# Two-layer perceiver: cross-attention, self-attention, selected feed-forward, routed experts

A Trainium2 kernel in raw Bass, and a series of changes to it. Each change is traced through the code, then its result is given.

Each cross-attention layer projects keys and values from the context, splits keys and queries into three bfloat16 parts, and takes 16 head pairs (8 per batch entry) through a score pass for the maximum, a second score pass for the exponentials, and a value product. TensorE writes all products into eight shared PSUM banks; ScalarE and VectorE read them out, and Pool builds the low key parts and the negated-maximum rows. The key parts are stored to `kscr` in HBM and loaded back by DMA into four `kpair` buffers, with the first layer's first pair taking a shorter path through `kfirst`. TensorE reads a flag to choose between a masked and an unmasked first layer. All ordering between engines and DMA comes from counted semaphores such as `k_staged`, `v_copied`, `max_done` and `k_stored0`.

## The kernel

This version passes the check below. Parts that the changes do not touch are left out, as marked.

~~~python
from contextlib import ExitStack
import numpy as np
import concourse.bass as bass
from concourse import mybir
F32 = mybir.dt.float32
BF16 = mybir.dt.bfloat16
U16 = mybir.dt.uint16
U32 = mybir.dt.uint32
I32 = mybir.dt.int32
ALU = mybir.AluOpType
ACT = mybir.ActivationFunctionType
AX = mybir.AxisListType
P = 128
B = 2
H = 16
HD = P // H
SK = 2048
NP = H // 2
NN = NP * B
KB = SK // P
PARTS = 3
SLOTS = [(0, 0), (0, 1), (0, 2), (1, 0), (1, 1), (2, 0)]
K_TIMES = [sum(kp == part for kp, _ in SLOTS) for part in range(PARTS)]
K_LOADS = 2 * PARTS
K_BASE = [sum(K_TIMES[:part]) * HD for part in range(PARTS)]
HR = len(SLOTS) * HD
HOFF = 64
VW = HD + 1
VP = 32
Q_BANK = (0, 1, 4, 5)
WARM = 36
EARLY_BANK = ((2, 3, 6, 7), (2, 3, 2, 3))
V_BANK = ((2, 3, 6, 2, 4, 5, 7, 4), (7, 6, 7, 6, 4, 5, 7, 4))
V_EARLY = (4, 4)
K_LATE = (1, 4)
U = 4
E = 16
FB = E * 64 // P
FB1 = FB + 1
GROUPS = 4
SCALE = float(HD) ** -0.5
BIG = 3.0e38
BIGHALF = 2.0e38
EPS = 1e-5
ROUTED_SCALE = 2.5
PK_A = dict(x=0, wk0=256, ident=384, wq0=512, wv0=640, wo0=768)
PK_A1_W = 512
PK_A_W = 896
PK_B = dict(wk1=0, wv1=128, wq1=256, wo1=384, w_oT=512, w_uv=640, w_uk=704, aq=768, ak=896, av=1024,
            aoT=1152, router=1280, hsel=1296, qsel=1300, sel_o=1304, bq=1322, bk=1323,
            fill=1324, nfill=1325, upper=1326)
PK_B_W = 1454
PK_C = dict(w_dq=0, w_uqT=128, w_dkv=256)
PK_C_W = 384
PK_R = dict(u=0, logits=8, bo1=16, bv=144, bout=272, ebias=400, ones=416)
PK_R_W = 544
PK_M = dict(gate=0, up=1152, down=2304)
PK_M_W = 3456
K1_BANK = (0, 1, 2, 3)
S_BANK = ((4, 5, 6, 7), (0, 1, 2, 3))
PV_BANK = (4, 0)
BACK_BANK = (5, 1)
SUF_BANK = 6
def perceiver_kernel(nc, packA, packB, packC, packR, packM, ffnW, ffnb, mask, ctxT, selq_d, rep_d, cm_d, out):
    with ExitStack() as ctx:
        def sb(name, shape, dt=F32):
            return ctx.enter_context(nc.sbuf_tensor(name, shape, dt))
        sems = {}
        def S(name):
            if name not in sems:
                sems[name] = ctx.enter_context(nc.semaphore(name))
            return sems[name]
        bank = ctx.enter_context(nc.psum_tensor("bank", [P, 8, 512], F32))
        kfirst = nc.dram_tensor("k_first_rows", (2 * HD, PARTS, SK), BF16, kind="Internal").ap()
        kscr = nc.dram_tensor("k_scratch", (2, B, PARTS, H, HD, SK), BF16, kind="Internal").ap()
        wA = sb("wA", [P, PK_A_W])
        wB = sb("wB", [P, PK_B_W])
        wC = sb("wC", [64, PK_C_W])
        wR = sb("wR", [1, PK_R_W])
        wM = sb("wM", [P, PK_M_W])
        ctxT_s = sb("ctxT_s", [P, B * SK])
        mask_s = sb("mask_s", [P, B, SK])
        selq = sb("selq", [P, 2 * PARTS * P], BF16)
        rep = sb("rep", [PARTS * E, FB * P], BF16)
        ident_b = sb("ident_b", [P, P], BF16)
        cm = sb("cm", [P, 2, 4, P], BF16)
        kparts = sb("kparts", [P, PARTS, B * SK], BF16)
        k_rest = [sb(f"k_rest{i}", [P, 512]) for i in range(4)]
        v_all = [sb(f"v_all{l}", [P, B, KB, H, VW]) for l in range(2)]
        kpair = [sb(f"kpair{i}", [P, SK], BF16) for i in range(U)]
        q_rows = sb("q_rows", [P, NP, B * P], BF16)
        q_rest = sb("q_rest", [P, B * P])
        q_parts = sb("q_parts", [P, PARTS, B * P], BF16)
        q_exp = [sb(f"q_exp{i}", [P, P], BF16) for i in range(2)]
        mx = [sb(f"mx{i}", [P, 4, 2]) for i in range(2)]
# ... lines 96 to 159 left out
        comb_parts = sb("comb_parts", [P, B, PARTS, E], BF16)
        combT = sb("combT", [PARTS * E, B * P], BF16)
        f_t = s_sb[:, :, :].rearrange("p w n -> p (w n)")[:, 0:FB1 * 256].rearrange("p (f t) -> p f t", t=256)
        f_h = dead_v[:, 0:FB1 * 256].rearrange("p (f t) -> p f t", t=256)
        f_a = kpair[0][:, :].bitcast(F32)[:, 0:512].rearrange("p (i t) -> p i t", i=2)
        f_c = wide[:, 0:4, :].rearrange("p w (i t) -> p (w i) t", t=256)
        def A_(k, w=P):
            return wA[:, PK_A[k]:PK_A[k] + w]
        def B_(k, w=P):
            return wB[:, PK_B[k]:PK_B[k] + w]
        def C_(k):
            return wC[:, PK_C[k]:PK_C[k] + P]
        def R_(k, w=P):
            return wR[0:1, PK_R[k]:PK_R[k] + w]
# ... lines 174 to 176 left out
        WK = [A_("wk0"), B_("wk1")]
        WV = [A_("wv0"), B_("wv1")]
        WQ = [A_("wq0"), B_("wq1")]
        WO = [A_("wo0"), B_("wo1")]
        def heads_ps(b):
            return bank[:, 7 - b, 256:256 + H * 9].rearrange("p (h c) -> p h c", c=9)
        def s_max_of(b):
            v = s_neg[:, b, :].rearrange("p (j r) -> p j r", j=4)[:, :, 0:P]
            return v.rearrange("p j (g r) -> p g j r", r=32)[:, :, :, 0]
        def r_bank(k):
            return 2 if k % 2 else 7
        def k_bank(l, c):
            return K1_BANK[c] if l else 4 + c
        def load_head(eng, l, p, b, u, a):
            for kp in range(PARTS):
                times = K_TIMES[kp]
                row = a * HOFF + K_BASE[kp]
                src = kscr[l, b, kp, p * 2 + a:p * 2 + a + 1, :, :].rearrange("h d t -> (h d) t")
                src = src.unsqueeze(1).to_broadcast([HD, times, SK])
                eng.dma_start(kpair[u][row:row + times * HD, :], src).then_inc(S(f"k_loaded{u}"), 16)
        def first_head(eng, a):
            for kp in range(PARTS):
                times = K_TIMES[kp]
                row = a * HOFF + K_BASE[kp]
                src = kfirst[a * HD:(a + 1) * HD, kp, :].unsqueeze(1).to_broadcast([HD, times, SK])
                eng.dma_start(kpair[0][row:row + times * HD, :], src).then_inc(S("k_loaded0"), 16)
        block = ctx.enter_context(nc.Block())
        @block.sync
        def _(sp):
            sp.dma_start(wA[:, 0:PK_A1_W], packA[:, 0:PK_A1_W]).then_inc(S("in_A"), 16)
            sp.dma_start(ctxT_s[:, 0:1024], ctxT[:, 0:1024]).then_inc(S("in_ctx0"), 16)
            sp.dma_start(wA[:, PK_A1_W:PK_A_W], packA[:, PK_A1_W:PK_A_W]).then_inc(S("in_A2"), 16)
            sp.dma_start(ctxT_s[:, 1024:2048], ctxT[:, 1024:2048]).then_inc(S("in_ctx1"), 16)
            sp.dma_start(selq[:, :].bitcast(U16), selq_d).then_inc(S("in_selq"), 16)
            for c in range(2, 4):
                sp.dma_start(ctxT_s[:, c * 1024:(c + 1) * 1024], ctxT[:, c * 1024:(c + 1) * 1024]) \
                    .then_inc(S(f"in_ctx{c}"), 16)
            for b in range(B):
                sp.dma_start(mask_s[:, b, :], mask[b, 0, :, :]).then_inc(S(f"in_mask{b}"), 16)
            def store_k(l, b, half):
                sp.wait_ge(S("k_low"), 8 * l + 4 * b + 2 * half + 2)
                t = half * SK // 2
                for kp in range(PARTS):
                    sp.dma_start(kscr[l, b, kp, :, :, t:t + SK // 2],
                                 kparts[:, kp, b * SK + t:b * SK + t + SK // 2]).then_inc(S(f"k_stored{b}"), 16)
            def load_k(l, p, b, u):
                for a in range(2):
                    load_head(sp, l, p, b, u, a)
            def cross_k(l, n):
                if n % NP == (l == 0 and n < NP):
                    sp.wait_ge(S(f"k_stored{n // NP}"), 16 * 2 * PARTS * (l + 1))
                if l or n >= U:
                    sp.wait_ge(S("b_done"), 8 * (NN * l + n - U + 1))
                load_k(l, n % NP, n // NP, n % U)
            store_k(0, 0, 0)
            sp.wait_ge(S("k_low"), 4)
            sp.dma_start(kfirst, kparts[0:2 * HD, :, 0:SK]).then_inc(S("k_first"), 16)
            store_k(0, 0, 1)
            sp.wait_ge(S("k_first"), 16)
            sp.wait_ge(S("k_ones"), U)
            first_head(sp, 0)
            for n in range(1, 3):
                cross_k(0, n)
            sp.dma_start(wB[:, :], packB).then_inc(S("in_B"), 16)
            for n in range(3, 6):
                cross_k(0, n)
            for half in range(2):
                store_k(0, 1, half)
                cross_k(0, 6 + half)
            sp.dma_start(biases[:, :, :].rearrange("p k d -> p (k d)"),
                         packR[0:1, PK_R["bo1"]:PK_R["bo1"] + 3 * P].to_broadcast([P, 3 * P])).then_inc(S("in_bias"), 16)
            sp.dma_start(wC[:, :], packC).then_inc(S("in_C"), 16)
            for n in range(8, NN):
# ... lines 250 to 255 left out
            sp.dma_start(wsel[:, :], ffnW[bass.ds(idx, 1), :, :]).then_inc(S("in_sel"), 16)
            sp.dma_start(bsel[:, :], ffnb[bass.ds(idx, 1), :].to_broadcast([P, P])).then_inc(S("in_sel"), 16)
            for half in range(2):
                store_k(1, 0, half)
            for n in range(6):
                cross_k(1, n)
            for half in range(2):
                store_k(1, 1, half)
                cross_k(1, 6 + half)
            for n in range(8, NN):
                cross_k(1, n)
# ... lines 267 to 270 left out
        def _(pool):
            pool.memset(mhalf[:, :], -0.5).then_inc(S("mhalf"), 1)
            two_ones = float(np.array([0x3F80, 0x3F80], np.uint16).view(np.float32)[0])
            for i in range(U):
                pool.memset(kpair[i][:, :].bitcast(F32), two_ones).then_inc(S("k_ones"), 1)
            def norm(ph):
                pool.wait_ge(S(f"{ph}_var"), 1)
                pool.tensor_tensor(y0[:, :], ve[:, :], mhalf[:, :], ALU.pow).then_inc(S(f"{ph}_y0"), 1)
            def prep_k(l, c):
                pool.wait_ge(S("k_mid"), 4 * l + c + 1)
                cols = slice(c * 512, (c + 1) * 512)
                pool.tensor_tensor(kparts[:, 2, cols], k_rest[c][:, :], kparts[:, 1, cols], ALU.subtract) \
                    .then_inc(S("k_low"), 1)
            def split_k(l, i):
                cols = slice((4 + i) * 512, (5 + i) * 512)
                done = 3 * (4 * l + i)
                pool.wait_ge(S("k_staged"), 4 * l + i + 1)
                pool.wait_ge(S("k_low"), 8 * l + 4 + i)
                if l and i == 0:
                    pool.wait_ge(S("k_stored1"), 16 * 2 * PARTS)
                pool.tensor_copy(kparts[:, 0, cols], s_sb[:, i, :]).then_inc(S("k_pool"), 1)
                pool.wait_ge(S("k_pool"), done + 1)
                pool.tensor_tensor(k_rest[i][:, :], s_sb[:, i, :], kparts[:, 0, cols], ALU.subtract) \
                    .then_inc(S("k_pool"), 1)
                pool.wait_ge(S("k_pool"), done + 2)
                pool.tensor_copy(kparts[:, 1, cols], k_rest[i][:, :]).then_inc(S("k_pool"), 1)
                pool.wait_ge(S("k_pool"), done + 3)
                pool.tensor_tensor(kparts[:, 2, cols], k_rest[i][:, :], kparts[:, 1, cols], ALU.subtract) \
                    .then_inc(S("k_low"), 1)
            def cross(l):
                g0 = NN * l
                for i in range(4 - K_LATE[l]):
                    split_k(l, i)
                for n in range(NN):
                    g = g0 + n
                    m3 = m_rows[n % 2][:, :].rearrange("q (a r) -> q a r", a=2)
                    pool.wait_ge(S("neg_done"), g + 1)
                    if g >= 2:
                        pool.wait_ge(S("qe_rows"), g - 1)
                    pool.tensor_copy(m3[:, :, HR], negm[n % 2][:, :]).then_inc(S("m_high"), 1)
                    pool.wait_ge(S("m_high"), g + 1)
                    pool.tensor_tensor(m3[:, :, HR + 1], negm[n % 2][:, :], m3[:, :, HR], ALU.subtract) \
                        .then_inc(S("m_rows"), 1)
                    if n < K_LATE[l]:
                        split_k(l, 4 - K_LATE[l] + n)
            def self_attention(l):
                if l:
# ... lines 318 to 320 left out
                    bias = biases[:, 1, :].rearrange("p (h d) -> p h d", h=H).unsqueeze(1)
                    pool.tensor_tensor(v, v, bias.to_broadcast([P, B, H, HD]), ALU.add).then_inc(S("v_biased"), 1)
                pool.wait_ge(S("q_s"), l + 1)
                for b in range(B):
# ... lines 325 to 340 left out
            pool.wait_ge(S("v32_zero"), 1)
            pool.memset(v32[:, :, :, HD:HD + 1], 1.0).then_inc(S("v32_ones"), 1)
            norm("n1")
            self_attention(0)
# ... lines 345 to 355 left out
        def _(act):
            act.dma_start(wR[:, :], packR).then_inc(S("in_R"), 16)
            chain = [0]
            def link(ins):
                chain[0] += 1
                ins.then_inc(S("act_link"), 1)
                act.wait_ge(S("act_link"), chain[0])
            def copy(dst, src, scale=1.0):
                return act.activation(dst, src, ACT.Copy, scale=scale)
            def prep_k(l, c):
                act.wait_ge(S("k_proj"), 4 * l + c + 1)
                if l and c == 0:
                    act.wait_ge(S("k_stored0"), 16 * 2 * PARTS)
                copy(kparts[:, 0, c * 512:(c + 1) * 512], bank[:, k_bank(l, c), :]).then_inc(S("k_high"), 1)
            def stage_k(l, i):
                act.wait_ge(S("k_ramp"), 4 * l + i + 1)
                copy(s_sb[:, i, :], bank[:, EARLY_BANK[l][i], :]).then_inc(S("k_staged"), 1)
            def prep_v(l, c):
                act.wait_ge(S("v_proj"), 8 * l + c + 1)
                copy(v_all[l][:, c // 4, c % 4 * 4:c % 4 * 4 + 4, :, 0:HD],
                     bank[:, V_BANK[l][c], :].rearrange("p (k h d) -> p k h d", k=4, h=H)).then_inc(S("v_copied"), 1)
            def norm(ph):
                act.wait_ge(S(f"{ph}_xnTp"), 1)
                copy(xnT[:, :], bank[:, 0, 0:256]).then_inc(S(f"{ph}_xnT"), 1)
            def query(l):
                act.wait_ge(S("q_proj"), l + 1)
                copy(q_parts[:, 0, :], bank[:, 1, 0:256], SCALE).then_inc(S("q_high"), 1)
            def put_rows(l, k):
                act.wait_ge(S("q_placed"), l + 1)
                copy(q_rows[:, 2 * k:2 * k + 2, :], bank[:, Q_BANK[k], :].rearrange("p (i q) -> p i q", i=2)) \
                    .then_inc(S("q_rows"), 1)
            def cross(l):
                g0 = NN * l
                def put_qe(n):
                    act.wait_ge(S("qe_rows"), g0 + n + 1)
                    copy(q_exp[n % 2][:, :], bank[:, 6, 0:P]).then_inc(S("qe_put"), 1)
                def take_o(n):
                    act.wait_ge(S("pv_done"), 4 * (g0 + n + 1))
                    copy(o_sb[n % 2][:, :], bank[:, 7, 0:P]).then_inc(S("o_taken"), 1)
                def exp_unit(n, j):
                    act.wait_ge(S("b_done"), 8 * (g0 + n) + j + 1)
                    if j % 2 == 0 and 4 * (g0 + n) + j // 2 >= 2:
                        act.wait_ge(S("pv_done"), 4 * (g0 + n) + j // 2 - 1)
                    act.activation(probs[:, j % 4, :], bank[:, 4 + j % 2, :], ACT.Exp).then_inc(S("exp_done"), 1)
                k1_after = {(14, 7): 0, (15, 2): 1, (15, 4): 2, (15, 6): 3}
                if l:
                    for k in range(2):
                        put_rows(l, k)
                else:
                    act.wait_ge(S("gum_sum"), 1)
                    act.activation(gum[:, 33:34], gum[:, 32:33], ACT.Ln).then_inc(S("gum_lse"), 1)
                    act.wait_ge(S("gum_lse"), 1)
                    act.activation(gum[:, 62:63], gum[:, 33:34], ACT.Exp, scale=-1.0)
                for c in range(V_EARLY[l], 8):
                    prep_v(l, c)
                put_qe(0)
                for n in range(NN):
                    for j in range(8):
                        exp_unit(n, j)
                        if j == 1 and n:
                            take_o(n - 1)
                        if j == 5 and n + 1 < NN:
                            put_qe(n + 1)
                        if l == 0 and (n, j) in k1_after:
                            prep_k(1, k1_after[n, j])
                take_o(NN - 1)
                act.wait_ge(S("oT_p"), l + 1)
                copy(oT[:, :], bank[:, 0, 0:256]).then_inc(S("oT"), 1)
# ... lines 424 to 443 left out
                def exp_group(b, g):
                    act.wait_ge(S("st_done"), 8 * l + 4 * b + g + 1)
                    act.activation(s_sb[:, 4 * b + g, :], bank[:, S_BANK[b][g], :], ACT.Exp).then_inc(S("s_exp"), 1)
# ... lines 447 to 467 left out
            act.wait_ge(S("gum_shift"), 1)
            act.activation(gum[:, 24:32], gum[:, 16:24], ACT.Exp).then_inc(S("gum_exp"), 1)
            for c in range(3):
                prep_k(0, c)
            norm("n0")
            prep_k(0, 3)
            query(0)
            for i in range(4):
                stage_k(0, i)
            prep_v(0, 0)
            act.wait_ge(S("in_mask1"), 16)
            act.activation(probs[:, :, :].rearrange("p w n -> p (w n)"), mask_s[:, 1, :], ACT.Abs,
                           accum_out=flag_f[:, 1:2]).then_inc(S("mask1_sum"), 1)
            act.wait_ge(S("k_ones"), U)
            act.wait_ge(S("k_first"), 16)
            first_head(act, 1)
            for k in range(2):
                put_rows(0, k)
            for c in range(1, V_EARLY[0]):
                prep_v(0, c)
            cross(0)
            for c in range(2):
                prep_v(1, c)
            norm("n1")
            self_attention(0)
            for c in range(2, 4):
                prep_v(1, c)
            for i in range(2):
                stage_k(1, i)
            norm("n2")
# ... lines 498 to 514 left out
            act.wait_ge(S("combT_p"), 1)
            copy(combT[:, :], bank[0:PARTS * E, 2, 0:256]).then_inc(S("combT"), 1)
            for f in range(4, FB1):
                tanh(f)
# ... lines 519 to 523 left out
        def _(dve):
            chain = [0]
            def link(ins):
                chain[0] += 1
                ins.then_inc(S("dve_link"), 1)
                dve.wait_ge(S("dve_link"), chain[0])
            V = nc.vector
            for i in range(2):
                V.memset(m_rows[i][:, :], 0.0).then_inc(S("m_zero"), 1)
                V.memset(v_all[i][:, :, :, :, HD:VW], 1.0).then_inc(S("v_zero"), 1)
            V.memset(ones_sq[:, :], 1.0)
            V.memset(r_gs[:, :, :], -BIG)
# ... lines 536 to 549 left out
            def norm(ph, before=None, after=None):
                for b in range(B):
                    last = V.bn_stats(st[:, b, :], x[:, b, :])
                link(last)
                for b in range(B):
                    last = V.bn_aggr(mv[:, b, :], st[:, b, :])
                link(last)
                V.tensor_scalar(ve[:, :], mv[:, :, 1], EPS, None, ALU.add).then_inc(S(f"{ph}_var"), 1)
                if before:
                    before()
                dve.wait_ge(S(f"{ph}_y0"), 1)
                link(V.scalar_tensor_tensor(yt[:, :], y0[:, :], -0.5, y0[:, :], ALU.mult, ALU.mult))
                link(V.tensor_tensor(yt[:, :], ve[:, :], yt[:, :], ALU.mult))
                link(V.scalar_tensor_tensor(rstd[:, :], yt[:, :], 1.5, y0[:, :], ALU.add, ALU.mult))
                for b in range(B):
                    V.tensor_scalar(xn[:, b, :], x[:, b, :], mv[:, b, 0:1], rstd[:, b:b + 1],
                                    ALU.subtract, ALU.mult).then_inc(S(f"{ph}_xn"), 1)
                if after:
                    after()
            def prep_k(l, c):
                k = 4 * l + c
                cols = slice(c * 512, (c + 1) * 512)
                dve.wait_ge(S("k_high"), k + 1)
                V.tensor_tensor(k_rest[c][:, :], bank[:, k_bank(l, c), :], kparts[:, 0, cols], ALU.subtract) \
                    .then_inc(S("k_rest1"), 1)
                dve.wait_ge(S("k_rest1"), k + 1)
                V.tensor_copy(kparts[:, 1, cols], k_rest[c][:, :]).then_inc(S("k_mid"), 1)
            def query(l):
                dve.wait_ge(S("q_high"), l + 1)
                link(V.scalar_tensor_tensor(q_rest[:, :], bank[:, 1, 0:256], SCALE, q_parts[:, 0, :],
                                            ALU.mult, ALU.subtract))
                link(V.tensor_copy(q_parts[:, 1, :], q_rest[:, :]))
                V.tensor_tensor(q_parts[:, 2, :], q_rest[:, :], q_parts[:, 1, :], ALU.subtract) \
                    .then_inc(S("q_split"), 1)
            def choose():
                dve.wait_ge(S("gum_lse"), 1)
                link(V.tensor_scalar(gum[:, 36:44], gum[:, 16:24], gum[:, 33:34], None, ALU.subtract))
                dve.wait_ge(S("gum_ln"), 1)
                link(V.tensor_tensor(gum[:, 44:52], gum[:, 36:44], gum[:, 8:16], ALU.subtract))
                link(V.max(gum[:, 52:60], gum[:, 44:52]))
                V.max_index(gidx[:, :], gum[:, 52:60], gum[:, 44:52]).then_inc(S("idx"), 1)
            def put_rows(l, k):
                dve.wait_ge(S("q_placed"), l + 1)
                V.tensor_copy(q_rows[:, 2 * k:2 * k + 2, :],
                              bank[:, Q_BANK[k], :].rearrange("p (i q) -> p i q", i=2)).then_inc(S("q_rows2"), 1)
            def cross(l):
                g0 = NN * l
                def maxima(n, w):
                    dve.wait_ge(S("a_done"), 4 * (g0 + n) + w + 1)
                    V.tensor_reduce(mx[n % 2][:, w, :], bank[:, 2 * (w % 2):2 * (w % 2) + 2, :], AX.X, ALU.max) \
                        .then_inc(S("max_done"), 1)
                def negate(n):
                    dve.wait_ge(S("max_done"), 4 * (g0 + n + 1))
                    if g0 + n >= 2:
                        dve.wait_ge(S("m_rows"), g0 + n - 1)
                    V.tensor_reduce(negm[n % 2][:, :], mx[n % 2][:, :, :].rearrange("p w a -> p a w"), AX.X, ALU.max,
                                    negate=True).then_inc(S("neg_done"), 1)
                def divide():
                    dve.wait_ge(S("o_heads"), g0 + NN)
                    for b in range(B):
                        V.reciprocal(o_rec[:, b, :], heads_ps(b)[:, :, HD]).then_inc(S("o_rec"), 1)
                    for b in range(B):
                        dve.wait_ge(S("o_rec"), B * l + b + 1)
                        V.tensor_tensor(onorm[:, b, :].rearrange("p (h d) -> p h d", h=H), heads_ps(b)[:, :, 0:HD],
                                        o_rec[:, b, :].unsqueeze(2).to_broadcast([P, H, HD]), ALU.mult) \
                            .then_inc(S("o_div"), 1)
                if l:
                    for k in range(2, 4):
                        put_rows(l, k)
                for w in range(4):
                    maxima(0, w)
                negate(0)
                for w in range(2):
                    maxima(1, w)
                for n in range(NN):
                    if n + 1 < NN:
                        maxima(n + 1, 2)
                        maxima(n + 1, 3)
                    elif l == 0:
                        prep_k(1, 1)
                        prep_k(1, 2)
                    if n + 1 < NN:
                        negate(n + 1)
                    if l == 0 and n == 2:
                        choose()
                    if n + 2 < NN:
                        maxima(n + 2, 0)
                        maxima(n + 2, 1)
                    elif l == 0:
                        prep_k(1, 0 if n + 1 < NN else 3)
                divide()
                if l == 0:
                    fold(1)
                for b in range(B):
                    dve.wait_ge(S("o_out"), 2 * l + b + 1)
                    last = V.tensor_tensor(x[:, b, :], bank[:, 1 + b, 0:P], x[:, b, :], ALU.add)
                link(last)
            def self_attention(l, within=None):
                heads4 = B_("hsel", 4).unsqueeze(2).to_broadcast([P, 4, P])
                def expand_k(b):
                    dve.wait_ge(S("k_s"), l + 1)
                    V.tensor_tensor(kexp[:, b, :, :], k_s[:, b, :].unsqueeze(1).to_broadcast([P, 4, P]), heads4,
                                    ALU.mult).then_inc(S("kexp"), 1)
                def s_max(b):
                    dve.wait_ge(S("sa_done"), 2 * l + b + 1)
                    neg = s_max_of(b)
                    if l == 0 and b == 0:
                        dve.wait_ge(S("neg_zero"), 1)
                    for i in range(2):
# ... lines 659 to 665 left out
                def finish(b):
# ... lines 667 to 678 left out
                    link(V.reciprocal(s_rec[:, b, :], o[:, :, HD]))
                    V.tensor_tensor(att[:, b, :].rearrange("p (h d) -> p h d", h=H), o[:, :, 0:HD],
                                    s_rec[:, b, :].unsqueeze(2).to_broadcast([P, H, HD]), ALU.mult) \
                        .then_inc(S("att"), 1)
                for b in range(B):
# ... lines 684 to 703 left out
            def gum_sum():
                dve.wait_ge(S("gum_exp"), 1)
                V.tensor_reduce(gum[:, 32:33], gum[:, 24:32], AX.X, ALU.add).then_inc(S("gum_sum"), 1)
            dve.wait_ge(S("in_A"), 16)
            norm("n0", gum_sum)
            for c in range(4):
                prep_k(0, c)
            query(0)
            dve.wait_ge(S("in_mask0"), 16)
            V.tensor_scalar(s_sb[:, 4:8, :].rearrange("p w n -> p (w n)"), mask_s[:, 0, :], 0.0, None, ALU.not_equal,
                            ALU.add, accum_out=flag_f[:, 0:1])
            dve.wait_ge(S("mask1_sum"), 1)
            V.tensor_scalar(flag_f[:, 2:3], flag_f[:, 1:2], 0.0, None, ALU.not_equal).then_inc(S("flag_rows"), 1)
            dve.wait_ge(S("flag_sum"), 1)
            V.tensor_copy(flag_i[:, :], bank[0:1, 7, 0:1]).then_inc(S("flag"), 1)
            for k in range(2, 4):
                put_rows(0, k)
            cross(0)
            def add_bias(bias, ready):
                ready()
                link(V.tensor_tensor(x[:, :, :], x[:, :, :], bias.unsqueeze(1).to_broadcast([P, B, P]), ALU.add))
            def n1_before():
                fold(2)
            def n1_after():
                fold(3)
            norm("n1", n1_before, n1_after)
# ... lines 730 to 746 left out
            link(V.tensor_tensor(r_scb[:, :, :], r_sc[:, :, :],
                                 bank[:, 1, 64:64 + E].unsqueeze(1).to_broadcast([P, B, E]), ALU.add))
            g4 = r_scb[:, :, :].rearrange("p b (g k) -> p (b g) k", k=4)
            V.tensor_tensor(r_six[:, :, 0:3], g4[:, :, 0:3], g4[:, :, 1:4], ALU.add)
# ... lines 751 to 801 left out
        def _(pe):
            T = nc.tensor
            def mm(out_, lhsT, rhs, start=True, stop=True, **kw):
                return T.matmul(out_, lhsT=lhsT, rhs=rhs, start=start, stop=stop, **kw)
            def prep_k(l, c):
                if l == 0:
                    pe.wait_ge(S(f"in_ctx{c // 2}"), 16)
                mm(bank[:, k_bank(l, c), :], WK[l], ctxT_s[:, c * 512:(c + 1) * 512]).then_inc(S("k_proj"), 1)
            def early_k(l, i):
                if l == 0:
                    pe.wait_ge(S(f"in_ctx{2 + i // 2}"), 16)
                    if i >= 2:
                        pe.wait_ge(S("k_rest1"), i + 1)
                elif i >= 2:
                    pe.wait_ge(S("k_staged"), 4 + i - 1)
                mm(bank[:, EARLY_BANK[l][i], :], WK[l], ctxT_s[:, (4 + i) * 512:(5 + i) * 512]).then_inc(S("k_ramp"), 1)
            def v_tile(out_, l, t):
                return mm(out_, ctxT_s[:, t * P:(t + 1) * P], WV[l])
            def prep_v(l, c):
                used = [i for i in range(c) if V_BANK[l][i] == V_BANK[l][c]]
                if used:
                    pe.wait_ge(S("v_copied"), 8 * l + used[-1] + 1)
                for i in range(4):
                    last = v_tile(bank[:, V_BANK[l][c], i * P:(i + 1) * P], l, 4 * c + i)
                last.then_inc(S("v_proj"), 1)
# ... lines 827 to 831 left out
            def norm(ph):
                transpose_xn(ph)
                pe.wait_ge(S(f"{ph}_xnT"), 1)
            def query(l):
                mm(bank[:, 1, 0:256], WQ[l], xnT[:, :]).then_inc(S("q_proj"), 1)
            def place_q():
                for i in range(2):
                    for s in range(PARTS):
                        for g in range(4):
                            r = slice(32 * g, 32 * g + 32)
                            o = (i * PARTS + s) * P
                            last = mm(bank[:, Q_BANK[g], i * 256:(i + 1) * 256], selq[r, o:o + P],
                                      q_parts[r, s, :], start=(s == 0), stop=(s == PARTS - 1))
                last.then_inc(S("q_placed"), 1)
            def cross(l, masked):
                g0 = NN * l
                def put_exp(n):
                    pe.wait_ge(S("m_rows"), g0 + n + 1)
                    if g0 + n:
                        pe.wait_ge(S("qe_put"), g0 + n)
                    mm(bank[:, 6, 0:P], m_rows[n % 2][:, :], ident_b[:, :], stop=False)
                    mm(bank[:, 6, 0:P], ident_b[:, :], q_rows[:, n % NP, (n // NP) * P:(n // NP + 1) * P], start=False) \
                        .then_inc(S("qe_rows"), 1)
                def a_ready(n, w):
                    if w == 0:
                        pe.wait_ge(S(f"k_loaded{n % U}"), K_LOADS * 16 * ((g0 + n) // U + 1))
                    if 4 * (g0 + n) + w >= 2:
                        pe.wait_ge(S("max_done"), 4 * (g0 + n) + w - 1)
                def a_head(n, w, a):
                    rows, keys = slice(a * HOFF, (a + 1) * HOFF), slice(w * 512, (w + 1) * 512)
                    o = bank[:, 2 * (w % 2) + a, :]
                    last = mm(o, q_rows[rows, n % NP, (n // NP) * P:(n // NP + 1) * P], kpair[n % U][rows, keys],
                              stop=not masked)
                    if masked:
                        last = mm(o, ident, mask_s[:, n // NP, keys], start=False)
                    return last
                def b_unit(n, j):
                    k, a = j // 2, j % 2
                    rows = slice(a * HOFF, (a + 1) * HOFF)
                    if j == 0:
                        pe.wait_ge(S("qe_put"), g0 + n + 1)
                    if n == 0 and j < 2:
                        pe.wait_ge(S("v_copied"), 8 * (l + 1))
                    if 8 * (g0 + n) + j >= 2:
                        pe.wait_ge(S("exp_done"), 8 * (g0 + n) + j - 1)
                    for t in range(4):
                        c = 4 * k + t
                        o = bank[:, 4 + j % 2, t * P:(t + 1) * P]
                        last = mm(o, kpair[n % U][rows, c * P:(c + 1) * P], q_exp[n % 2][rows, :], stop=not masked)
                        if masked:
                            last = mm(o, mask_s[:, n // NP, c * P:(c + 1) * P], ident, start=False)
                    last.then_inc(S("b_done"), 1)
                def pv_group(n, k):
                    if k == 0 and g0 + n:
                        pe.wait_ge(S("o_taken"), g0 + n)
                    pe.wait_ge(S("exp_done"), 8 * (g0 + n) + 2 * k + 2)
                    for t in range(4):
                        for a in range(2):
                            row = (2 * a + t % 2) * 32
                            last = mm(bank[row:row + VW, 7, 0:P], v_all[l][:, n // NP, 4 * k + t, n % NP * 2 + a, :],
                                      probs[:, 2 * (k % 2) + a, t * P:(t + 1) * P],
                                      start=(k == 0 and t < 2), stop=(k == KB // 4 - 1 and t >= 2))
                    last.then_inc(S("pv_done"), 1)
                def heads(n):
                    if g0 + n == 0:
                        pe.wait_ge(S("in_B"), 16)
                    pe.wait_ge(S("o_taken"), g0 + n + 1)
                    mm(heads_ps(n // NP)[:, n % NP * 2:n % NP * 2 + 2, :], o_sb[n % 2][:, :], sel_o) \
                        .then_inc(S("o_heads"), 1)
                k1_at = {(14, 3): 0, (15, 0): 1, (15, 1): 2, (15, 2): 3}
                pe.wait_ge(S("q_rows"), 2 * (l + 1))
                pe.wait_ge(S("q_rows2"), 2 * (l + 1))
                pe.wait_ge(S("v_copied"), 8 * l + V_EARLY[l])
                for i, (n, w) in enumerate([(0, 0), (0, 1), (0, 2), (0, 3), (1, 0), (1, 1)]):
                    a_ready(n, w)
                    a_head(n, w, 0)
                    a_head(n, w, 1).then_inc(S("a_done"), 1)
                    if 1 <= i < 5:
                        prep_v(l, V_EARLY[l] + i - 1)
                put_exp(0)
                for n in range(NN):
                    for k in range(4):
                        an, aw = (n + 1, 2 + k) if k < 2 else (n + 2, k - 2)
                        if k == 3 and n + 1 < NN:
                            put_exp(n + 1)
                        b_unit(n, 2 * k)
                        if an < NN:
                            a_ready(an, aw)
                            a_head(an, aw, 1)
                            a_head(an, aw, 0).then_inc(S("a_done"), 1)
                        b_unit(n, 2 * k + 1)
                        if k == 1 and n:
                            heads(n - 1)
                        if l == 0 and (n, k) in k1_at:
                            if n + 1 < NN:
                                pe.wait_ge(S("max_done"), 4 * NN)
# ... lines 928 to 934 left out
            def cross_out(l):
                pe.wait_ge(S("o_div"), B * (l + 1))
                pe.wait_ge(S("max_done"), 4 * NN * (l + 1))
                if l == 0:
                    pe.wait_ge(S("k_rest1"), 4 + 3)
                for b in range(B):
                    last = T.transpose(bank[:, 0, b * P:(b + 1) * P], onorm[:, b, :], ident)
                last.then_inc(S("oT_p"), 1)
                if l == 0:
                    pe.wait_ge(S("in_B"), 16)
                    pe.wait_ge(S("in_C"), 16)
                    mm(bank[:, 4, 0:P], C_("w_dq"), C_("w_uqT"))
                    mm(bank[:, 4, P:2 * P], C_("w_uqT"), C_("w_dq"))
                    mm(bank[0:64, 4, 2 * P:3 * P], B_("w_uv", 64), B_("w_oT")).then_inc(S("fold1"), 1)
                pe.wait_ge(S("oT"), l + 1)
                for b in range(B):
                    last = mm(bank[:, 1 + b, 0:P], oT[:, b * P:(b + 1) * P], WO[l])
                    last.then_inc(S("o_out"), 1)
                if l == 0:
                    pe.wait_ge(S("fold1_c"), 1)
                    mm(bank[:, 5, 0:P], C_("w_dkv"), v_eff[:, :])
                    mm(bank[0:64, 5, P:2 * P], B_("w_uk", 64), w_gT[:, :]).then_inc(S("fold2"), 1)
            def self_attention(l):
                wq, wk, wv = (B_("aq"), B_("ak"), B_("av")) if l else (w_g[:, :], wk_eff[:, :], wv_eff[:, :])
                mm(bank[:, 1, 0:256], wq, xnT[:, :]).then_inc(S("q_self"), 1)
                if l == 0:
                    pe.wait_ge(S("fold3_c"), 1)
                mm(bank[:, 2, 0:256], wk, xnT[:, :]).then_inc(S("k_self"), 1)
                if l == 0:
                    pe.wait_ge(S("k_rest1"), 4 + 4)
                for b in range(B):
                    last = mm(bank[:, 3, b * P:(b + 1) * P], xnT[:, b * P:(b + 1) * P], wv)
                last.then_inc(S("v_self"), 1)
                if l == 0:
                    pe.wait_ge(S("v_copied"), 8 + 2)
                    pe.wait_ge(S("in_M"), 48)
                def group(g):
                    return slice(32 * g, 32 * g + 32)
                def mask(b, t, groups):
                    for c in range(4):
                        for g in groups:
                            mm(bank[group(c), S_BANK[b][g], :].rearrange("p (j k) -> p j k", j=4),
                               ident_b[group(g), group(g)], cm[group(g), t, c, :].unsqueeze(1).to_broadcast([32, 4, P]),
                               stop=False)
                def scores(b):
# ... lines 980 to 1051 left out
                mm(bank[:, 7, 0:P], m_rows[i % 2][:, :], m_rows[i % 2][:, :])
            pe.wait_ge(S("in_A"), 16)
            for c in range(3):
                prep_k(0, c)
            transpose_xn("n0")
            prep_k(0, 3)
            pe.wait_ge(S("n0_xnT"), 1)
            pe.wait_ge(S("in_A2"), 16)
            query(0)
            for i in range(4):
                early_k(0, i)
            for c in range(2):
                pe.wait_ge(S("k_staged"), c + 1)
                prep_v(0, c)
            pe.wait_ge(S("q_split"), 1)
            pe.wait_ge(S("k_rest1"), 4)
            pe.wait_ge(S("in_selq"), 16)
            place_q()
            pe.wait_ge(S("k_staged"), 4)
            prep_v(0, 2)
            pe.wait_ge(S("flag_rows"), 1)
            mm(bank[0:1, 7, 0:1], flag_f[:, 0:1], ones_col, stop=False)
            mm(bank[0:1, 7, 0:1], flag_f[:, 2:3], ones_col, start=False).then_inc(S("flag_sum"), 1)
            pe.wait_ge(S("m_zero"), 2)
            pe.wait_ge(S("idents"), 1)
            prep_v(0, 3)
            pe.wait_ge(S("flag"), 1)
            entries = pe.value_load(flag_i[0:1, 0:1], min_val=0, max_val=P * B * SK)
            with pe.If(entries > 0):
                cross(0, True)
            with pe.Else():
                cross(0, False)
            cross_out(0)
            for c in range(2):
                prep_v(1, c)
            pe.wait_ge(S("fold2_c"), 1)
            mm(bank[:, 4, 0:P], C_("w_dkv"), k_effT[:, :]).then_inc(S("fold3"), 1)
            norm("n1")
            self_attention(0)
            pe.wait_ge(S("att"), 2)
            for c in range(2, 4):
                prep_v(1, c)
            for i in range(2):
                early_k(1, i)
            norm("n2")
            pe.wait_ge(S("in_sel"), 32)
            for b in range(B):
                last = mm(bank[:, 1, b * P:(b + 1) * P], xnT[:, b * P:(b + 1) * P], wsel[:, :])
            last.then_inc(S("ff_out"), 1)
            for i in range(2, 4):
                early_k(1, i)
            norm("n3")
            query(1)
            pe.wait_ge(S("q_split"), 2)
            pe.wait_ge(S("v_copied"), 8 + 4)
            pe.wait_ge(S("k_staged"), 4 + 4)
            place_q()
            cross(1, False)
            cross_out(1)
            norm("n4")
            self_attention(1)
            norm("n5")
            for b in range(B):
                mm(bank[:, 1, b * E:(b + 1) * E], xnT[:, b * P:(b + 1) * P], B_("router", E))
            mm(bank[:, 1, 64:64 + E], ones_row, R_("ebias", E)).then_inc(S("r_logits"), 1)
# ... lines 1117 to 1156 left out
def constants():
# ... lines 1158 to 1181 left out
    cm = np.tile(cm.reshape(32, 8 * P), (4, 1)).astype(np.uint16)
    return cm, fill, later.T.astype(np.float32), selq.reshape(P, 2 * PARTS * P), sel_o.reshape(P, 18), hsel, qsel, rep
def kernel(**inp):
# ... lines 1185 to 1212 left out
    for name, a in ins.items():
        a = np.ascontiguousarray(a)
        arrays["in_" + name] = a
        args.append(nc.dram_tensor("in_" + name, a.shape, mybir.dt.from_np(a.dtype), kind="ExternalInput").ap())
    out = nc.dram_tensor("out_0", (B, P, P), F32, kind="ExternalOutput").ap()
# ... lines 1218 to 1221 left out
~~~

## The check

Each version is built for the chip and then run in the instruction-level simulator with its race detector on. The run must end, and the outputs must be finite and agree with the reference within bounds. A version can fail by a data race (a PSUM bank conflict among them), a semaphore race, a deadlock, NaN or inf, wrong values, a read of memory that it has not written, or a refusal by the build. The simulator fills memory that was never written with NaN and refuses most reads of bytes that still belong to an earlier tile.

## Change 1, to the kernel above

~~~diff
--- before.py
+++ after.py
@@ -30,8 +30,8 @@
 Q_BANK = (0, 1, 4, 5)
 WARM = 36
 EARLY_BANK = ((2, 3, 6, 7), (2, 3, 2, 3))
-V_BANK = ((2, 3, 6, 2, 4, 5, 7, 4), (7, 6, 7, 6, 4, 5, 7, 4))
-V_EARLY = (4, 4)
+V_BANK = ((2, 3, 6, 7, 4, 5, 7, 4), (7, 6, 7, 6, 4, 5, 7, 4))
+V_EARLY = (3, 4)
 K_LATE = (1, 4)
 U = 4
 E = 16
@@ -474,7 +474,6 @@
             query(0)
             for i in range(4):
                 stage_k(0, i)
-            prep_v(0, 0)
             act.wait_ge(S("in_mask1"), 16)
             act.activation(probs[:, :, :].rearrange("p w n -> p (w n)"), mask_s[:, 1, :], ACT.Abs,
                            accum_out=flag_f[:, 1:2]).then_inc(S("mask1_sum"), 1)
@@ -483,7 +482,7 @@
             first_head(act, 1)
             for k in range(2):
                 put_rows(0, k)
-            for c in range(1, V_EARLY[0]):
+            for c in range(V_EARLY[0]):
                 prep_v(0, c)
             cross(0)
             for c in range(2):
@@ -588,12 +587,12 @@
                 link(V.tensor_tensor(gum[:, 44:52], gum[:, 36:44], gum[:, 8:16], ALU.subtract))
                 link(V.max(gum[:, 52:60], gum[:, 44:52]))
                 V.max_index(gidx[:, :], gum[:, 52:60], gum[:, 44:52]).then_inc(S("idx"), 1)
-            def put_rows(l, k):
-                dve.wait_ge(S("q_placed"), l + 1)
-                V.tensor_copy(q_rows[:, 2 * k:2 * k + 2, :],
-                              bank[:, Q_BANK[k], :].rearrange("p (i q) -> p i q", i=2)).then_inc(S("q_rows2"), 1)
             def cross(l):
                 g0 = NN * l
+                def put_rows(k):
+                    dve.wait_ge(S("q_placed"), l + 1)
+                    V.tensor_copy(q_rows[:, 2 * k:2 * k + 2, :],
+                                  bank[:, Q_BANK[k], :].rearrange("p (i q) -> p i q", i=2)).then_inc(S("q_rows2"), 1)
                 def maxima(n, w):
                     dve.wait_ge(S("a_done"), 4 * (g0 + n) + w + 1)
                     V.tensor_reduce(mx[n % 2][:, w, :], bank[:, 2 * (w % 2):2 * (w % 2) + 2, :], AX.X, ALU.max) \
@@ -613,14 +612,14 @@
                         V.tensor_tensor(onorm[:, b, :].rearrange("p (h d) -> p h d", h=H), heads_ps(b)[:, :, 0:HD],
                                         o_rec[:, b, :].unsqueeze(2).to_broadcast([P, H, HD]), ALU.mult) \
                             .then_inc(S("o_div"), 1)
-                if l:
-                    for k in range(2, 4):
-                        put_rows(l, k)
+                for k in range(2, 4):
+                    put_rows(k)
                 for w in range(4):
                     maxima(0, w)
-                negate(0)
                 for w in range(2):
                     maxima(1, w)
+                    if w == 0:
+                        negate(0)
                 for n in range(NN):
                     if n + 1 < NN:
                         maxima(n + 1, 2)
@@ -716,8 +715,6 @@
             V.tensor_scalar(flag_f[:, 2:3], flag_f[:, 1:2], 0.0, None, ALU.not_equal).then_inc(S("flag_rows"), 1)
             dve.wait_ge(S("flag_sum"), 1)
             V.tensor_copy(flag_i[:, :], bank[0:1, 7, 0:1]).then_inc(S("flag"), 1)
-            for k in range(2, 4):
-                put_rows(0, k)
             cross(0)
             def add_bias(bias, ready):
                 ready()
@@ -901,13 +898,14 @@
                 k1_at = {(14, 3): 0, (15, 0): 1, (15, 1): 2, (15, 2): 3}
                 pe.wait_ge(S("q_rows"), 2 * (l + 1))
                 pe.wait_ge(S("q_rows2"), 2 * (l + 1))
-                pe.wait_ge(S("v_copied"), 8 * l + V_EARLY[l])
+                if l == 0:
+                    prep_v(0, V_EARLY[0])
                 for i, (n, w) in enumerate([(0, 0), (0, 1), (0, 2), (0, 3), (1, 0), (1, 1)]):
                     a_ready(n, w)
                     a_head(n, w, 0)
                     a_head(n, w, 1).then_inc(S("a_done"), 1)
                     if 1 <= i < 5:
-                        prep_v(l, V_EARLY[l] + i - 1)
+                        prep_v(l, 3 + i)
                 put_exp(0)
                 for n in range(NN):
                     for k in range(4):
@@ -1060,22 +1058,21 @@
             query(0)
             for i in range(4):
                 early_k(0, i)
-            for c in range(2):
-                pe.wait_ge(S("k_staged"), c + 1)
-                prep_v(0, c)
             pe.wait_ge(S("q_split"), 1)
             pe.wait_ge(S("k_rest1"), 4)
             pe.wait_ge(S("in_selq"), 16)
             place_q()
+            for c in range(V_EARLY[0]):
+                pe.wait_ge(S("k_staged"), c + 1)
+                prep_v(0, c)
             pe.wait_ge(S("k_staged"), 4)
-            prep_v(0, 2)
             pe.wait_ge(S("flag_rows"), 1)
             mm(bank[0:1, 7, 0:1], flag_f[:, 0:1], ones_col, stop=False)
             mm(bank[0:1, 7, 0:1], flag_f[:, 2:3], ones_col, start=False).then_inc(S("flag_sum"), 1)
+            pe.wait_ge(S("flag"), 1)
             pe.wait_ge(S("m_zero"), 2)
+            pe.wait_ge(S("v_copied"), V_EARLY[0])
             pe.wait_ge(S("idents"), 1)
-            prep_v(0, 3)
-            pe.wait_ge(S("flag"), 1)
             entries = pe.value_load(flag_i[0:1, 0:1], min_val=0, max_val=P * B * SK)
             with pe.If(entries > 0):
                 cross(0, True)
~~~

The first layer's V tiles move behind `place_q`, the fourth going to bank 7 inside `cross`, while VectorE's `put_rows` moves into `cross` and `negate(0)` follows `maxima(1, 0)`. Two things are to be checked: whether each `prep_v(0, c)` writes its bank only after that bank's earlier contents have been read, and whether the new VectorE order leaves no circular wait with TensorE over `max_done` and `q_rows2`.

After `place_q()`, TensorE waits for `k_staged` at c + 1 and writes V tiles 0, 1 and 2 to banks 2, 3 and 6. Those banks last held `early_k(0, 0)` to `early_k(0, 2)`, and the ScalarE copies that read them raise `k_staged`. Bank 7 held `early_k(0, 3)` and then the flag sum; `k_staged` at 4 precedes the sum, and `flag` at 1 precedes `prep_v(0, 3)`. Tiles 4 and 5 take banks 4 and 5 after `q_rows2` reaches 2. Tiles 6 and 7 reuse banks 7 and 4, and `used[-1]` makes them wait for `v_copied` at 4 and 5. Each write follows its bank's last read, and the wait for `v_copied` at 3 before `value_load` puts the copies of tiles 0 to 2 ahead of the score units that reuse banks 2 and 3.

VectorE's `put_rows` waits for `q_placed`, which TensorE raises before the flag sum, so `q_rows2` reaches 2 without TensorE's `cross`. `maxima(1, 0)` needs `a_done` at 5, and that unit's `a_ready` needs `max_done` at 3, supplied by `maxima(0, 0)` to `maxima(0, 2)`. Unit (1, 1) needs 4. TensorE first depends on `negate(0)` through `m_rows` in `put_exp(0)`, after all six units, so no circle forms.

Verdict: it passes the check.

Result: the version passed the check.

## Change 2, to the kernel above

~~~diff
--- before.py
+++ after.py
@@ -30,8 +30,8 @@
 Q_BANK = (0, 1, 4, 5)
 WARM = 36
 EARLY_BANK = ((2, 3, 6, 7), (2, 3, 2, 3))
-V_BANK = ((2, 3, 6, 2, 4, 5, 7, 4), (7, 6, 7, 6, 4, 5, 7, 4))
-V_EARLY = (4, 4)
+V_BANK = ((2, 3, 6, 7, 4, 5, 7, 4), (7, 6, 7, 6, 4, 5, 7, 4))
+V_EARLY = (3, 4)
 K_LATE = (1, 4)
 U = 4
 E = 16
@@ -223,7 +223,7 @@
                 for a in range(2):
                     load_head(sp, l, p, b, u, a)
             def cross_k(l, n):
-                if n % NP == (l == 0 and n < NP):
+                if n % NP == 0:
                     sp.wait_ge(S(f"k_stored{n // NP}"), 16 * 2 * PARTS * (l + 1))
                 if l or n >= U:
                     sp.wait_ge(S("b_done"), 8 * (NN * l + n - U + 1))
@@ -474,7 +474,6 @@
             query(0)
             for i in range(4):
                 stage_k(0, i)
-            prep_v(0, 0)
             act.wait_ge(S("in_mask1"), 16)
             act.activation(probs[:, :, :].rearrange("p w n -> p (w n)"), mask_s[:, 1, :], ACT.Abs,
                            accum_out=flag_f[:, 1:2]).then_inc(S("mask1_sum"), 1)
@@ -483,7 +482,7 @@
             first_head(act, 1)
             for k in range(2):
                 put_rows(0, k)
-            for c in range(1, V_EARLY[0]):
+            for c in range(V_EARLY[0]):
                 prep_v(0, c)
             cross(0)
             for c in range(2):
@@ -901,13 +900,14 @@
                 k1_at = {(14, 3): 0, (15, 0): 1, (15, 1): 2, (15, 2): 3}
                 pe.wait_ge(S("q_rows"), 2 * (l + 1))
                 pe.wait_ge(S("q_rows2"), 2 * (l + 1))
-                pe.wait_ge(S("v_copied"), 8 * l + V_EARLY[l])
+                if l == 0:
+                    prep_v(0, V_EARLY[0])
                 for i, (n, w) in enumerate([(0, 0), (0, 1), (0, 2), (0, 3), (1, 0), (1, 1)]):
                     a_ready(n, w)
                     a_head(n, w, 0)
                     a_head(n, w, 1).then_inc(S("a_done"), 1)
                     if 1 <= i < 5:
-                        prep_v(l, V_EARLY[l] + i - 1)
+                        prep_v(l, 3 + i)
                 put_exp(0)
                 for n in range(NN):
                     for k in range(4):
@@ -1060,22 +1060,21 @@
             query(0)
             for i in range(4):
                 early_k(0, i)
-            for c in range(2):
-                pe.wait_ge(S("k_staged"), c + 1)
-                prep_v(0, c)
             pe.wait_ge(S("q_split"), 1)
             pe.wait_ge(S("k_rest1"), 4)
             pe.wait_ge(S("in_selq"), 16)
             place_q()
+            for c in range(V_EARLY[0]):
+                pe.wait_ge(S("k_staged"), c + 1)
+                prep_v(0, c)
             pe.wait_ge(S("k_staged"), 4)
-            prep_v(0, 2)
             pe.wait_ge(S("flag_rows"), 1)
             mm(bank[0:1, 7, 0:1], flag_f[:, 0:1], ones_col, stop=False)
             mm(bank[0:1, 7, 0:1], flag_f[:, 2:3], ones_col, start=False).then_inc(S("flag_sum"), 1)
+            pe.wait_ge(S("flag"), 1)
             pe.wait_ge(S("m_zero"), 2)
+            pe.wait_ge(S("v_copied"), V_EARLY[0])
             pe.wait_ge(S("idents"), 1)
-            prep_v(0, 3)
-            pe.wait_ge(S("flag"), 1)
             entries = pe.value_load(flag_i[0:1, 0:1], min_val=0, max_val=P * B * SK)
             with pe.If(entries > 0):
                 cross(0, True)
~~~

The first layer's V tiles move behind `place_q`, the fourth going to bank 7 inside `cross`, and `cross_k` now waits for `k_stored` only where `n % NP == 0`. Two things are to be checked: whether bank 7 is free of the flag sum when `prep_v(0, 3)` writes it, and whether every layer-0 load from `kscr` is ordered after the `store_k` transfers that fill it.

VectorE copies the flag sum out of bank 7 and raises `flag` with that copy. `pe.wait_ge(S("flag"), 1)` stands before `value_load`, and `prep_v(0, V_EARLY[0])`, which writes bank 7, stands inside `cross`, after it. Bank 7 is free of the sum.

The sync queue issues `store_k(0, 0, 0)`, the `kfirst` transfer and `store_k(0, 0, 1)`, waits for `k_first` and `k_ones`, and reaches `cross_k(0, 1)`. `NP` is 8, so `n % NP == 0` is false for n = 1 to 7, and layer 0 never calls `cross_k` with n = 0. With n = 1 below `U` = 4, `load_k` starts with no wait on `k_stored0`.

Its first load reads head 2 of `kscr[0, 0, 0]` over all 2048 keys. Keys 1024 to 2047 come from `store_k(0, 0, 1)`, whose three transfers carry the second 48 of the 96 counts. They are queued behind `kfirst`, so `k_first` does not cover them. The Trainium skill's page "DMA: Bandwidth & Descriptors" states that a shared queue does not order such a read after the write; only the completion semaphore does. The load races with the store.

Verdict: it fails with a data race.

Result: the version failed with a data race.

~~~text
RaceCondition: Single-core race (core 0)
READ(k_scratch) without proper synchronization with prior op WRITE(k_scratch) that updates k_stored0 to 64, but this READ only waited on k_stored0 >= 48. Both are SDMA packets (numbered per (queue, engine) ring, over the whole run, in the order their producers registered them): prior is packets on HWDGE queue of SP (qSPDynamicHW) engines 0,1,2,3,4,5,6,7,8,9,10,11,12,13,14,15 (#13 on engine 0); current is packets on HWDGE queue of SP (qSPDynamicHW) engines 0,1,2,3,4,5,6,7 (#19 on engine 0): the two DMAs spray these bytes over their engines differently (or the simulator does not know which engin [cut]
[cut]
~~~

## Change 3, to the kernel above

~~~diff
--- before.py
+++ after.py
@@ -30,8 +30,8 @@
 Q_BANK = (0, 1, 4, 5)
 WARM = 36
 EARLY_BANK = ((2, 3, 6, 7), (2, 3, 2, 3))
-V_BANK = ((2, 3, 6, 2, 4, 5, 7, 4), (7, 6, 7, 6, 4, 5, 7, 4))
-V_EARLY = (4, 4)
+V_BANK = ((2, 3, 6, 7, 4, 5, 7, 4), (7, 6, 7, 6, 4, 5, 7, 4))
+V_EARLY = (3, 4)
 K_LATE = (1, 4)
 U = 4
 E = 16
@@ -474,7 +474,6 @@
             query(0)
             for i in range(4):
                 stage_k(0, i)
-            prep_v(0, 0)
             act.wait_ge(S("in_mask1"), 16)
             act.activation(probs[:, :, :].rearrange("p w n -> p (w n)"), mask_s[:, 1, :], ACT.Abs,
                            accum_out=flag_f[:, 1:2]).then_inc(S("mask1_sum"), 1)
@@ -483,7 +482,7 @@
             first_head(act, 1)
             for k in range(2):
                 put_rows(0, k)
-            for c in range(1, V_EARLY[0]):
+            for c in range(V_EARLY[0]):
                 prep_v(0, c)
             cross(0)
             for c in range(2):
@@ -901,13 +900,14 @@
                 k1_at = {(14, 3): 0, (15, 0): 1, (15, 1): 2, (15, 2): 3}
                 pe.wait_ge(S("q_rows"), 2 * (l + 1))
                 pe.wait_ge(S("q_rows2"), 2 * (l + 1))
-                pe.wait_ge(S("v_copied"), 8 * l + V_EARLY[l])
+                if l == 0:
+                    prep_v(0, V_EARLY[0])
                 for i, (n, w) in enumerate([(0, 0), (0, 1), (0, 2), (0, 3), (1, 0), (1, 1)]):
                     a_ready(n, w)
                     a_head(n, w, 0)
                     a_head(n, w, 1).then_inc(S("a_done"), 1)
                     if 1 <= i < 5:
-                        prep_v(l, V_EARLY[l] + i - 1)
+                        prep_v(l, 3 + i)
                 put_exp(0)
                 for n in range(NN):
                     for k in range(4):
@@ -1060,22 +1060,21 @@
             query(0)
             for i in range(4):
                 early_k(0, i)
-            for c in range(2):
-                pe.wait_ge(S("k_staged"), c + 1)
-                prep_v(0, c)
             pe.wait_ge(S("q_split"), 1)
             pe.wait_ge(S("k_rest1"), 4)
             pe.wait_ge(S("in_selq"), 16)
             place_q()
+            for c in range(V_EARLY[0]):
+                pe.wait_ge(S("k_staged"), c + 1)
+                prep_v(0, c)
             pe.wait_ge(S("k_staged"), 4)
-            prep_v(0, 2)
             pe.wait_ge(S("flag_rows"), 1)
             mm(bank[0:1, 7, 0:1], flag_f[:, 0:1], ones_col, stop=False)
             mm(bank[0:1, 7, 0:1], flag_f[:, 2:3], ones_col, start=False).then_inc(S("flag_sum"), 1)
+            pe.wait_ge(S("flag"), 1)
             pe.wait_ge(S("m_zero"), 2)
+            pe.wait_ge(S("v_copied"), 4)
             pe.wait_ge(S("idents"), 1)
-            prep_v(0, 3)
-            pe.wait_ge(S("flag"), 1)
             entries = pe.value_load(flag_i[0:1, 0:1], min_val=0, max_val=P * B * SK)
             with pe.If(entries > 0):
                 cross(0, True)
@@ -1091,20 +1090,15 @@
             pe.wait_ge(S("att"), 2)
             for c in range(2, 4):
                 prep_v(1, c)
-            for i in range(2):
-                early_k(1, i)
             norm("n2")
             pe.wait_ge(S("in_sel"), 32)
             for b in range(B):
                 last = mm(bank[:, 1, b * P:(b + 1) * P], xnT[:, b * P:(b + 1) * P], wsel[:, :])
             last.then_inc(S("ff_out"), 1)
-            for i in range(2, 4):
-                early_k(1, i)
             norm("n3")
             query(1)
             pe.wait_ge(S("q_split"), 2)
-            pe.wait_ge(S("v_copied"), 8 + 4)
-            pe.wait_ge(S("k_staged"), 4 + 4)
+            pe.wait_ge(S("v_copied"), 8)
             place_q()
             cross(1, False)
             cross_out(1)
~~~

The first layer's V tiles move behind `place_q`, the fourth into `cross`; TensorE's `early_k(1, i)` calls go, and it now waits for `v_copied` at 4 before `value_load` and at 8 before the second `place_q`. Two things are to be checked: whether `v_copied` can reach 4 from tiles issued before `value_load`, and whether every `k_ramp` count that `stage_k(1, i)` awaits is still produced.

TensorE's `prep_v` raises `v_proj` once per tile, and ScalarE's `prep_v` raises `v_copied` once per tile after waiting for `v_proj` at c + 1. With `V_EARLY[0]` = 3, TensorE issues tiles 0, 1 and 2 before `value_load`; tile 3 is `prep_v(0, V_EARLY[0])` inside `cross`. ScalarE copies three tiles, enters `cross(0)`, and waits in `prep_v(0, 3)` for `v_proj` at 4.

TensorE stands at `pe.wait_ge(S("v_copied"), 4)` with the count at 3. The fourth count needs ScalarE's fourth copy, that copy needs the fourth product, and the product stands behind TensorE's own wait. The circle is closed. VectorE then waits in `maxima(0, 0)` for `a_done` at 1, and Pool waits for `neg_done` at 1.

The second place holds another fault. `early_k(0, i)` raises `k_ramp` to 4, the layer-1 calls are deleted, and `stage_k(1, 0)` still waits for 5. That wait lies on ScalarE after `cross(0)` and `self_attention(0)`, so the `v_copied` circle is met first.

Verdict: it deadlocks.

Result: the version deadlocked.

~~~text
DeadlockException: Deadlock detected!
simulate(): machine quiescent with 29 timeline(s) still parked — deadlock:
  core 0 I-1694: parked on SemWait { wait: SyncWait { sync_type: semaphore, id: 225, ant_name: Some("a_done"), wait_mode: sem_ge_imm, wait_value: Some(1), wait_reg: None }, receive_overhead_ns: 7 }
  core 0 I-1696: parked on DeviceAcquire { device: Engine { engine: DVE, component: WAIT_STAGE }, role: OTHER, parts: DeviceParts { mask: 65535, mode: 0 } }
  core 0 I-1698: parked on DeviceAcquire { device: Engine { engine: DVE, component: WAIT_STAGE }, role: OTHER, parts: DeviceParts { mask: 65535, mode: 0 } }
  core 0 I-1700: parked on DeviceAcquire { device: Engine { engine: DVE, component: WAIT_STAGE }, role: OTHER, parts: DeviceParts { mask: 65535, mode: 0 } }
[cut]
~~~

## Change 4, to the kernel above

This one passes the check and is taken as given; later changes start from it.

~~~diff
--- before.py
+++ after.py
@@ -30,8 +30,8 @@
 Q_BANK = (0, 1, 4, 5)
 WARM = 36
 EARLY_BANK = ((2, 3, 6, 7), (2, 3, 2, 3))
-V_BANK = ((2, 3, 6, 2, 4, 5, 7, 4), (7, 6, 7, 6, 4, 5, 7, 4))
-V_EARLY = (4, 4)
+V_BANK = ((2, 3, 6, 7, 4, 5, 7, 4), (7, 6, 7, 6, 4, 5, 7, 4))
+V_EARLY = (3, 4)
 K_LATE = (1, 4)
 U = 4
 E = 16
@@ -71,7 +71,6 @@
                 sems[name] = ctx.enter_context(nc.semaphore(name))
             return sems[name]
         bank = ctx.enter_context(nc.psum_tensor("bank", [P, 8, 512], F32))
-        kfirst = nc.dram_tensor("k_first_rows", (2 * HD, PARTS, SK), BF16, kind="Internal").ap()
         kscr = nc.dram_tensor("k_scratch", (2, B, PARTS, H, HD, SK), BF16, kind="Internal").ap()
         wA = sb("wA", [P, PK_A_W])
         wB = sb("wB", [P, PK_B_W])
@@ -194,12 +193,6 @@
                 src = kscr[l, b, kp, p * 2 + a:p * 2 + a + 1, :, :].rearrange("h d t -> (h d) t")
                 src = src.unsqueeze(1).to_broadcast([HD, times, SK])
                 eng.dma_start(kpair[u][row:row + times * HD, :], src).then_inc(S(f"k_loaded{u}"), 16)
-        def first_head(eng, a):
-            for kp in range(PARTS):
-                times = K_TIMES[kp]
-                row = a * HOFF + K_BASE[kp]
-                src = kfirst[a * HD:(a + 1) * HD, kp, :].unsqueeze(1).to_broadcast([HD, times, SK])
-                eng.dma_start(kpair[0][row:row + times * HD, :], src).then_inc(S("k_loaded0"), 16)
         block = ctx.enter_context(nc.Block())
         @block.sync
         def _(sp):
@@ -223,18 +216,16 @@
                 for a in range(2):
                     load_head(sp, l, p, b, u, a)
             def cross_k(l, n):
-                if n % NP == (l == 0 and n < NP):
+                if n % NP == 0:
                     sp.wait_ge(S(f"k_stored{n // NP}"), 16 * 2 * PARTS * (l + 1))
                 if l or n >= U:
                     sp.wait_ge(S("b_done"), 8 * (NN * l + n - U + 1))
                 load_k(l, n % NP, n // NP, n % U)
-            store_k(0, 0, 0)
-            sp.wait_ge(S("k_low"), 4)
-            sp.dma_start(kfirst, kparts[0:2 * HD, :, 0:SK]).then_inc(S("k_first"), 16)
-            store_k(0, 0, 1)
-            sp.wait_ge(S("k_first"), 16)
+            for half in range(2):
+                store_k(0, 0, half)
+            sp.wait_ge(S("k_stored0"), 16 * 2 * PARTS)
             sp.wait_ge(S("k_ones"), U)
-            first_head(sp, 0)
+            load_head(sp, 0, 0, 0, 0, 0)
             for n in range(1, 3):
                 cross_k(0, n)
             sp.dma_start(wB[:, :], packB).then_inc(S("in_B"), 16)
@@ -474,17 +465,16 @@
             query(0)
             for i in range(4):
                 stage_k(0, i)
-            prep_v(0, 0)
             act.wait_ge(S("in_mask1"), 16)
             act.activation(probs[:, :, :].rearrange("p w n -> p (w n)"), mask_s[:, 1, :], ACT.Abs,
                            accum_out=flag_f[:, 1:2]).then_inc(S("mask1_sum"), 1)
-            act.wait_ge(S("k_ones"), U)
-            act.wait_ge(S("k_first"), 16)
-            first_head(act, 1)
             for k in range(2):
                 put_rows(0, k)
-            for c in range(1, V_EARLY[0]):
+            for c in range(V_EARLY[0]):
                 prep_v(0, c)
+            act.wait_ge(S("k_stored0"), 16 * 2 * PARTS)
+            act.wait_ge(S("k_ones"), U)
+            load_head(act, 0, 0, 0, 0, 1)
             cross(0)
             for c in range(2):
                 prep_v(1, c)
@@ -712,12 +702,12 @@
             dve.wait_ge(S("in_mask0"), 16)
             V.tensor_scalar(s_sb[:, 4:8, :].rearrange("p w n -> p (w n)"), mask_s[:, 0, :], 0.0, None, ALU.not_equal,
                             ALU.add, accum_out=flag_f[:, 0:1])
+            for k in range(2, 4):
+                put_rows(0, k)
             dve.wait_ge(S("mask1_sum"), 1)
             V.tensor_scalar(flag_f[:, 2:3], flag_f[:, 1:2], 0.0, None, ALU.not_equal).then_inc(S("flag_rows"), 1)
             dve.wait_ge(S("flag_sum"), 1)
             V.tensor_copy(flag_i[:, :], bank[0:1, 7, 0:1]).then_inc(S("flag"), 1)
-            for k in range(2, 4):
-                put_rows(0, k)
             cross(0)
             def add_bias(bias, ready):
                 ready()
@@ -901,13 +891,14 @@
                 k1_at = {(14, 3): 0, (15, 0): 1, (15, 1): 2, (15, 2): 3}
                 pe.wait_ge(S("q_rows"), 2 * (l + 1))
                 pe.wait_ge(S("q_rows2"), 2 * (l + 1))
-                pe.wait_ge(S("v_copied"), 8 * l + V_EARLY[l])
+                if l == 0:
+                    prep_v(0, V_EARLY[0])
                 for i, (n, w) in enumerate([(0, 0), (0, 1), (0, 2), (0, 3), (1, 0), (1, 1)]):
                     a_ready(n, w)
                     a_head(n, w, 0)
                     a_head(n, w, 1).then_inc(S("a_done"), 1)
                     if 1 <= i < 5:
-                        prep_v(l, V_EARLY[l] + i - 1)
+                        prep_v(l, 3 + i)
                 put_exp(0)
                 for n in range(NN):
                     for k in range(4):
@@ -1060,22 +1051,21 @@
             query(0)
             for i in range(4):
                 early_k(0, i)
-            for c in range(2):
-                pe.wait_ge(S("k_staged"), c + 1)
-                prep_v(0, c)
             pe.wait_ge(S("q_split"), 1)
             pe.wait_ge(S("k_rest1"), 4)
             pe.wait_ge(S("in_selq"), 16)
             place_q()
+            for c in range(V_EARLY[0]):
+                pe.wait_ge(S("k_staged"), c + 1)
+                prep_v(0, c)
             pe.wait_ge(S("k_staged"), 4)
-            prep_v(0, 2)
             pe.wait_ge(S("flag_rows"), 1)
             mm(bank[0:1, 7, 0:1], flag_f[:, 0:1], ones_col, stop=False)
             mm(bank[0:1, 7, 0:1], flag_f[:, 2:3], ones_col, start=False).then_inc(S("flag_sum"), 1)
+            pe.wait_ge(S("flag"), 1)
             pe.wait_ge(S("m_zero"), 2)
+            pe.wait_ge(S("v_copied"), V_EARLY[0])
             pe.wait_ge(S("idents"), 1)
-            prep_v(0, 3)
-            pe.wait_ge(S("flag"), 1)
             entries = pe.value_load(flag_i[0:1, 0:1], min_val=0, max_val=P * B * SK)
             with pe.If(entries > 0):
                 cross(0, True)
~~~

## Change 5, on top of change 4

~~~diff
--- before.py
+++ after.py
@@ -957,7 +957,7 @@
                     last = mm(bank[:, 3, b * P:(b + 1) * P], xnT[:, b * P:(b + 1) * P], wv)
                 last.then_inc(S("v_self"), 1)
                 if l == 0:
-                    pe.wait_ge(S("v_copied"), 8 + 2)
+                    pe.wait_ge(S("v_copied"), 6)
                     pe.wait_ge(S("in_M"), 48)
                 def group(g):
                     return slice(32 * g, 32 * g + 32)
@@ -1049,16 +1049,12 @@
             pe.wait_ge(S("n0_xnT"), 1)
             pe.wait_ge(S("in_A2"), 16)
             query(0)
-            for i in range(4):
-                early_k(0, i)
+            for c in range(4):
+                prep_v(0, c)
             pe.wait_ge(S("q_split"), 1)
             pe.wait_ge(S("k_rest1"), 4)
             pe.wait_ge(S("in_selq"), 16)
             place_q()
-            for c in range(V_EARLY[0]):
-                pe.wait_ge(S("k_staged"), c + 1)
-                prep_v(0, c)
-            pe.wait_ge(S("k_staged"), 4)
             pe.wait_ge(S("flag_rows"), 1)
             mm(bank[0:1, 7, 0:1], flag_f[:, 0:1], ones_col, stop=False)
             mm(bank[0:1, 7, 0:1], flag_f[:, 2:3], ones_col, start=False).then_inc(S("flag_sum"), 1)
~~~

Before `place_q`, TensorE now issues four `prep_v(0, c)` calls in place of `early_k(0, i)`, the later V calls and `k_staged` waits there go, and the `v_copied` wait in `self_attention` becomes 6. Two things are to be checked: whether `prep_v` writes banks 6 and 7 only after `prep_k`'s products there are read, and whether `k_ramp` reaches the counts `stage_k(0, i)` awaits.

`prep_k(0, 2)` writes its product to bank 6, since `k_bank(0, 2)` is 4 + 2. ScalarE copies it and raises `k_high` to 3; VectorE then reads bank 6 again in `V.tensor_tensor(k_rest[c][:, :], ...)` and raises `k_rest1` to 3. `early_k(0, 2)` wrote bank 6 behind a wait for that count.

Now `prep_v(0, 2)` writes bank 6, and `used` is empty, so it waits for nothing. TensorE has passed `n0_xnT`, which covers ScalarE's earlier copy, but VectorE runs `norm("n0")` before its `prep_k` loop, so that signal does not cover the subtraction. `pe.wait_ge(S("k_rest1"), 4)` follows all four calls. TensorE can overwrite the product while VectorE reads it, on all 128 partitions. The Trainium skill's page "PSUM — Partial Sum Buffer" calls two engines on one bank and quadrant a collision.

The second place is a further fault: the layer-0 `early_k` calls are gone, and `stage_k(0, 0)` waits for `k_ramp` at 1. That stall withholds `mask1_sum`, then `flag_rows`. TensorE issues the bank 6 write before its `flag_rows` wait, so the race comes first.

Verdict: it fails with a data race.

Result: the version failed with a data race.

~~~text
PsumBankConflict: PSUM bank conflict (core 0): PE WRITE(bank) and the earlier DVE READ(bank) both use PSUM bank 6, partitions 0-31, and nothing orders them: the earlier instruction is DVE instruction #26 and engine PE is only synchronized with DVE instructions through #21. Two engines may not access one 2048-byte PSUM bank within the same 32-partition quadrant at the same time, reads included and whether or not their bytes overlap (here partitions 0-127 on DVE and 0-127 on PE): the bank is one single-ported RAM per partition and the hardware does not arbitrate. On trn2 the NEFF runs to completion and NRT reports TRAINIUM_NC_ERROR_TYPE_PSUM_COLLISION (NRT_EXEC_COMPLETED_WITH_ERR, code 1004), a colliding read can return corrupted data and a colliding Activation or DVE write is mostly dropped; measured for every pairing of a PE write, an Activation read or write and a DVE read or write in one block, clean across quadrants and across banks. Order the two with a semaphore wait, or put them on different banks. (neuron-cc's scheduler fences such pairs, in a pass concourse does not run; Tile serializes the accesses to each PSUM bank.)
[cut]
~~~
